# A change to a kernel

A Trainium2 kernel in raw Bass. Each change is traced through the code before it is run; then its result is given, and at the end why.

## The inputs

From the reference program:

~~~python
kernel_name = 'mk_adj_ffn_d1_adj_r2_2ec9cd'
~~~

The reference program's inputs, by name, type and shape:

~~~text
x: float32 [4096, 128]
adj: int32 [4096, 4096]
L0_gnn_inlayer2: float32 [4096, 128]
L0_gnn_W: float32 [128, 128]
L0_gnn_b: float32 [128]
L0_gnn_w1: float32 [128]
L0_gnn_b1: float32 [1]
L0_gnn_w2: float32 [128]
L0_gnn_b2: float32 [1]
L0_ffn_gate_w: float32 [128, 8]
L0_ffn_gate_b: float32 [8]
L0_ffn_W1: float32 [8, 128, 256]
L0_ffn_b1: float32 [8, 256]
L0_ffn_W2: float32 [8, 256, 128]
L0_ffn_b2: float32 [8, 128]
~~~

## The kernel

This version passes the check below. Parts that the changes do not touch are left out, as marked.

~~~python
from contextlib import ExitStack
import concourse.bass as bass
from concourse import mybir
P = 128
ALU = mybir.AluOpType
ACT = mybir.ActivationFunctionType
F32 = mybir.dt.float32
F16 = mybir.dt.float16
U8 = mybir.dt.uint8
U32 = mybir.dt.uint32
I32 = mybir.dt.int32
AX_X = mybir.AxisListType.X
# ... lines 13 to 16 left out
X_SCALE = 1024.0
W_SCALE = 256.0
C_SCALE = 64.0
ROUND = 2.0 ** 23
def gnn_moe_kernel(nc, x, adj, in2, gnn_w, gnn_b, gnn_w1, gnn_b1, gnn_w2, gnn_b2,
                   gate_w, gate_b, W1, b1, W2, b2, sorted_x, choice_y, out):
    N, D = x.shape
    E, _, H = W1.shape
    NK = N // P
    ST = 512
    NS = N // ST
    TS = ST // P
# ... lines 29 to 37 left out
    FC = H // P
    LAG = 2
    RW = D + 4
    TW = 256
    TP = TW // P
    XR = 12
# ... lines 44 to 54 stand in the diff
        def sb(name, shape, dt=F32):
            return ctx.enter_context(nc.sbuf_tensor(name, shape, dt))
        def sem(name):
            return ctx.enter_context(nc.semaphore(name))
        bank = ctx.enter_context(nc.psum_tensor("bank", [P, 8, 512], F32))
        maskT = sb("maskT", [P, 2, ST // 32, NB, 32, 4], U8)
        mask = sb("mask", [P, SLOTS, PS_, QJ], U8)
        g_row = sb("g_row", [P, N])
        Y = sb("Y", [P, NK, D])
        x2 = sb("x2", [P, NK, D])
        share1 = sb("share1", [P, N])
        rows = sb("rows", [P, NK, RW])
        share3 = sb("share3", [P, N])
# ... lines 68 to 73 left out
        row_id = rows[:, :, D].bitcast(I32)
# ... lines 75 to 128 left out
        b1T = sb("b1T", [P, E * FC])
        b2hl = sb("b2hl", [2, E * D], F16)
        upper = sb("upper", [2, 1])
        lower = sb("lower", [2, 1])
        ones16 = sb("ones16", [P, P], F16)
        scale16 = sb("scale16", [2, P], F16)
# ... lines 135 to 139 left out
        expert = sb("expert", [1, NT], I32)
# ... lines 141 to 145 left out
        xt = carve(XR * TP * RW).rearrange("p (r s w) -> p r s w", r=XR, s=TP)
        xt16 = xt.bitcast(F16)
        xt_id = xt.bitcast(I32)
        xtT = carve(2 * TW).bitcast(F16).rearrange("p (r v t) -> p r v t", r=2, v=2)
        h = carve(2 * FC * TW).rearrange("p (r f t) -> p r f t", r=2, f=FC)
        hh = carve(HR * FC * TW // 2).bitcast(F16).rearrange("p (r f t) -> p r f t", r=HR, f=FC)
        hl = carve(HR * FC * TW // 2).bitcast(F16).rearrange("p (r f t) -> p r f t", r=HR, f=FC)
# ... lines 153 to 159 stand in the diff
        lg = gr[:, 0:256].rearrange("p (n e) -> p n e", e=E)
        pr = gr[:, 256:512].rearrange("p (n e) -> p n e", e=E)
        code = gr[:, 512:768].rearrange("p (n e) -> p n e", e=E)
        sel1 = gr[:, 768:1024].rearrange("p (n e) -> p n e", e=E)
        sel2 = gr[:, 1024:1280].rearrange("p (n e) -> p n e", e=E)
        sels = gr[:, 768:1280].rearrange("p (v n e) -> p v n e", v=2, e=E)
        rowv = gr[:, 1280:1280 + 6 * NK].rearrange("p (v n) -> p v n", v=6)
        sel16 = gr[:, 1472:1600].bitcast(F16).rearrange("p (n e) -> p n e", e=E)
        place = gr[:, 1600:1856].rearrange("p (n e) -> p n e", e=E)
# ... lines 169 to 175 stand in the diff
        tend = gr[:, 2640:2648]
        cw = gr[:, 2960:2960 + (NK - HEAD * TS) * E].rearrange("p (n e) -> p n e", e=E)
        tile_e = gr[0:1, 2900:2900 + NT]
        past = gr[0:1, 2648:2648 + NT * E].rearrange("p (t e) -> p t e", e=E)
# ... lines 180 to 186 stand in the diff
        small_in = sem("small_in")
        late_in = sem("late_in")
# ... lines 189 to 196 left out
        dve_const = sem("dve_const")
        brep_done = sem("brep_done")
# ... lines 199 to 204 stand in the diff
        filled = sem("filled")
        g_copied = sem("g_copied")
# ... lines 207 to 224 left out
        wsplit = sem("wsplit")
# ... lines 226 to 229 left out
        dve_step = sem("dve_step")
# ... lines 231 to 233 left out
        oT_copied = sem("oT_copied")
        n_ready = sem("n_ready")
        post_step = sem("post_step")
# ... lines 237 to 244 left out
        x2_kept = sem("x2_kept")
# ... lines 246 to 251 left out
        xtc_ready = sem("xtc_ready")
# ... lines 253 to 257 left out
        cw_ready = sem("cw_ready")
        expert_ready = sem("expert_ready")
        ids_moved = sem("ids_moved")
        sorted_in = [sem(f"sorted_in{v}") for v in range(2)]
        xt_in = [sem(f"xt_in{i}") for i in range(XR)]
# ... lines 263 to 265 left out
        gelu_done = sem("gelu_done")
# ... lines 267 to 269 left out
        y_done = sem("y_done")
        y_out = [sem(f"y_out{i}") for i in range(YR)]
        dh_ready = sem("dh_ready")
        dgelu_done = sem("dgelu_done")
        dhigh_done = sem("dhigh_done")
        dlow_done = sem("dlow_done")
# ... lines 276 to 282 stand in the diff
        def need(eng, s, v):
            if not (isinstance(v, int) and v <= 0):
                eng.wait_ge(s, v)
# ... lines 286 to 289 left out
        adj_v = adj.rearrange("(t s i) (q j) -> t q i s j", s=ST // 32, i=32, q=Q)
        out_v = out.rearrange("(n t p) d -> n p t d", t=TS, p=P)
        sums = bank[:, 5:8:2, :].rearrange("p b (t c) -> p b t c", c=256)
        ROWS = (1, 2, 5, 6, 7, 4)
# ... lines 294 to 302 stand in the diff
            half = NK // 2
            sp.dma_start(W_sb[:], gnn_w).then_inc(small_in, 16)
            for v, src in enumerate((gnn_w1, gnn_w2)):
                sp.dma_start(w_col[:, v:v + 1], src.rearrange("(p a) -> p a", a=1)).then_inc(small_in, 16)
            for n in range(2):
                part = slice(n * half, (n + 1) * half)
                sp.dma_start(in2_j[:, part], by_k(in2)[:, part]).then_inc(in2_in[n], 16)
            sp.wait_ge(f1row_ready, NB)
            sp.dma_start(x2[:], x.rearrange("(n p) d -> p n d", p=P)).then_inc(xn_in, 16)
            sp.wait_ge(c_used, NK)
            sp.wait_ge(y_rows, NK + 1)
            sp.wait_ge(S_ready, 1)
# ... lines 315 to 327 stand in the diff
                        sp.wait_ge(s_in, 16 * HEAD * TS)
                    sp.wait_ge(turned, NS * NP)
                if t >= XR:
# ... lines 331 to 346 stand in the diff
            for s in range(HEAD + 1, NS):
                store_dense(s)
            sp.wait_ge(out_done, 16 * NS)
        @block.gpsimd
        def _(pool):
            pool.memset(lower[:], 1.0).then_inc(pool_step, 1)
# ... lines 353 to 389 left out
            def split(raw, hi, lo, done):
                n, splits[0] = splits[0], splits[0] + 1
                pool.tensor_scalar(raw, raw, W_SCALE, None, ALU.mult).then_inc(w_step, 1)
# ... lines 393 to 395 left out
                pool.tensor_tensor(lo, raw, hi, ALU.subtract).then_inc(done, 1)
# ... lines 397 to 409 left out
            pool.iota(row_id, [[P, NK]], base=0, channel_multiplier=1)
            pool.iota(tile_i[:], [[1, NT]], base=0, channel_multiplier=0).then_inc(pool_step, 1)
            pool.wait_ge(pool_step, 10)
# ... lines 413 to 430 stand in the diff
                                   ALU.subtract).then_inc(xlp_ready, 1)
            def place_row(v, n):
                pool.indirect_dma_start(out=sorted_x, out_offset=bass.IndirectOffsetOnAxis(ap=slot_i[:, v, n:n + 1].bitcast(U32), axis=0),
                                        in_=rows[:, n], in_offset=None).then_inc(sorted_in[v], 16)
# ... lines 435 to 441 stand in the diff
                for i in range(TP):
                    pool.indirect_dma_start(out=choice_y, out_offset=bass.IndirectOffsetOnAxis(ap=xt_id[:, t % XR, i, D:D + 1].bitcast(U32), axis=0),
                                            in_=y_sb[:, t % YR, i], in_offset=None).then_inc(y_out[t % YR], 16)
            for s in range(4, NS):
# ... lines 446 to 452 stand in the diff
                    pool.iota(fill[:, :, D].bitcast(I32), [[P, YR * TP]], base=2 * N, channel_multiplier=1).then_inc(fill_made, 1)
            low_rows(4)
# ... lines 455 to 462 left out
            pool.wait_ge(xs_ready, NS)
            pool.tensor_copy(x2[:, (NS - 1) * TS:NS * TS, :], xs[:]).then_inc(x2_kept, 1)
            for t in range(NT):
                place_choice(t)
# ... lines 467 to 478 stand in the diff
        @block.scalar
        def _(act):
# ... lines 481 to 486 left out
            for n, (dst, src) in enumerate(small):
                if len(src.shape) == 3:
                    src = src.rearrange("p a e -> p (a e)")
                act.dma_start(dst, src).then_inc(small_in if n < 1 else late_in, 16)
            act.wait_ge(dve_const, 1)
            in2T_t = in2T.rearrange("d (b e q a1 a0) -> d a0 e q b a1", a0=8, e=4, q=Q, b=NB)
            for b in range(NB):
                act.wait_ge(in2t_ready, b + 1)
                act.activation(in2T_t[:, b], bank[:, TURN[b % 4], :].rearrange("p (e q b a) -> p e q b a", e=4, q=Q, b=NB),
                               ACT.Copy).then_inc(in2t_act, 1)
            act.wait_ge(b1_ready, 1)
            act.activation(b1T[:], bank[:, 3, 0:E * FC], ACT.Copy).then_inc(b1_copied, 1)
            act.wait_ge(mv1_ready, 1)
            act.activation(sd1[:], mv1[:, :, 1], ACT.Sqrt, bias=eps[:]).then_inc(sd1_ready, 1)
            def normed(k0, k1):
                for k in range(k0, k1):
                    act.activation(xin[:, k], x_j[:, k], ACT.Identity, bias=nmrs[:, k:k + 1],
                                   scale=rs1[:, k:k + 1]).then_inc(xin_made, 1)
# ... lines 505 to 509 left out
            def g_part(b):
                act.wait_ge(f1row_ready, b + 1)
                act.activation(g_row[:, ST * b:ST * b + ST], bank[:, ROWS[b % len(ROWS)], :],
                               ACT.Exp, bias=bias_g[:], scale=STEEP).then_inc(grow_ready, 1)
            g_part(0)
            normed(NK // 2, NK)
            def post_a(s, par):
                act.wait_ge(c_used, s * NK + NK)
                act.activation(oT[:], bank[:, par, :], ACT.Copy).then_inc(oT_copied, 1)
            def post_b(s):
                act.wait_ge(xs_ready, s + 1)
                act.activation(x2[:, bass.ds(s * TS, TS), :], xs[:], ACT.Copy).then_inc(x2_kept, 1)
            def post_std(s):
                act.wait_ge(mv2_ready, s + 1)
                act.activation(sd2[:], mv2[:, :, 1], ACT.Sqrt, bias=eps2[:], scale=X_SCALE ** -2).then_inc(sd2_ready, 1)
            def post_c(s):
                if s < NS - 1:
                    act.wait_ge(x2_kept, s + 1)
# ... lines 528 to 530 left out
                for t in range(TS):
                    ins = act.activation(xn2[:, t], xs[:, t], ACT.Identity, bias=nmr[:, t:t + 1], scale=rs2[:, t:t + 1])
                ins.then_inc(xn2_ready, 1)
                act.wait_ge(xn2_ready, s + 1)
                act.activation(rows16[:, s * TS:s * TS + TS, 0:D], xn2[:], ACT.Copy).then_inc(xtok_ready, 1)
            def post_d(s):
                act.wait_ge(xt_ready, s + 1)
                if s == HEAD + 1:
                    act.wait_ge(filled, 48)
                act.activation(xT_of(s).rearrange("p v t -> p (v t)"), bank[:, 5, :].bitcast(F16), ACT.Copy).then_inc(xtc_ready, 1)
            def route_exp(r):
                n0, n1 = GROUP[r]
                act.wait_ge(lgd_ready, r + 1)
                act.activation(pr[:, n0:n1], lg[:, n0:n1], ACT.Exp).then_inc(pr_ready, 1)
            def supertile(s, first=False, last=False):
                par = s % 2
                for p in range(STEPS):
                    if first:
                        for k in range(AHEAD + 4 * p, min(AHEAD + 4 * p + 4, NK)):
                            act.activation(Y[:, k, 0:D - 1], x_j[:, k, 0:D - 1], ACT.Identity, bias=nmru[:, k:k + 1],
# ... lines 551 to 558 stand in the diff
                        post_std(s - 1)
                    if p == 4 and not first:
                        post_c(s - 1)
                    if p == 5 and not first:
                        post_d(s - 1)
                    if p == 1 and s == 2:
# ... lines 565 to 570 stand in the diff
                g_part(b)
# ... lines 572 to 621 stand in the diff
            steps = [0, 0]
            def link(ins):
# ... lines 624 to 632 left out
            dve.tensor_scalar(b_rep, ones[:], b_col[:], None, ALU.mult).then_inc(brep_done, 1)
            dve.wait_ge(gc_done, 1)
            dve.tensor_copy(G12[:], bank[:, 4, 0:4]).then_inc(g_copied, 1)
# ... lines 636 to 652 left out
            for n in range(2):
                dve.wait_ge(xj_in[n], 64)
                last = stats(n * B1, (n + 1) * B1)
# ... lines 656 to 696 left out
            POST = 3
            def post_0(s):
                dve.wait_ge(oT_copied, s + 1)
                dve.tensor_scalar(empty[:], oT[:], 0.0, None, ALU.is_equal).then_inc(empty_ready, 1)
            def post_a(s):
                dve.wait_ge(n_ready, s + 1)
                dve.reciprocal(rinv[:].rearrange("p (b t) -> p b t", b=2), sums[:, :, :, D]).then_inc(rinv_ready, 1)
            def post_sum(s):
                dve.wait_ge(rinv_ready, s + 1)
                for t in range(TS):
                    own = x2[:, s * TS + t] if isinstance(s, int) else x2[:, bass.ds(s * TS + t, 1), :].squeeze(1)
                    ins = dve.scalar_tensor_tensor(xs[:, t], sums[:, t // 2, t % 2, 0:D], rinv[:, t:t + 1],
                                                   own, ALU.mult, ALU.add)
                ins.then_inc(xs_ready, 1)
            def post_b(s, n):
                if n == 0:
                    dve.wait_ge(xs_ready, s + 1)
                    for t in range(TS):
                        ins = dve.bn_stats(st2[:, t], xs[:, t])
                    ins.then_inc(post_step, 1)
                if n == 1:
                    for t in range(TS):
                        ins = dve.bn_aggr(mv2[:, t], st2[:, t])
                    ins.then_inc(mv2_ready, 1)
                if n == 2:
                    dve.wait_ge(sd2_ready, s + 1)
                    dve.reciprocal(rs2[:], sd2[:]).then_inc(post_step, 1)
                if n == 3:
                    dve.scalar_tensor_tensor(nmr[:], mv2[:, :, 0], -1.0, rs2[:], ALU.mult, ALU.mult).then_inc(nmr_ready, 1)
# ... lines 726 to 738 left out
            def route_a(r):
                n0, n1 = GROUP[r]
                dve.wait_ge(lg_kept, n1 // TS)
                L = lg[:, n0:n1, :]
                link(dve.tensor_reduce(rowv[:, 0, n0:n1], L, AX_X, ALU.max))
                tt(L, L, rowv[:, 0, n0:n1].unsqueeze(2).to_broadcast([P, n1 - n0, E]), ALU.subtract).then_inc(lgd_ready, 1)
            def route_b(r):
                n0, n1 = GROUP[r]
                g = n1 - n0
                L, Pr, code_, s1, s2 = (t[:, n0:n1, :] for t in (lg, pr, code, sel1, sel2))
                row = lambda v: rowv[:, v, n0:n1]
                tok = lambda v: row(v).unsqueeze(2).to_broadcast([P, g, E])
# ... lines 751 to 757 left out
                for chosen, t, top in ((s1, Pr, 4), (s2, L, 5)):
# ... lines 759 to 770 left out
                    if chosen is s1:
                        yield
                        dve.wait_ge(dve_step, done)
                        done = mark(dve.scalar_tensor_tensor(L, s1, -2.0, Pr, ALU.mult, ALU.add))
                        yield
                        dve.wait_ge(dve_step, done)
# ... lines 777 to 783 stand in the diff
                    dve.wait_ge(dve_step, done)
# ... lines 785 to 797 stand in the diff
                done = mark(dve.tensor_scalar(tcount, bank[:, 4, ST - E:ST], 1.0 / TW, 0.5 - 0.5 / TW, ALU.mult, ALU.add))
                yield
                dve.wait_ge(dve_step, done)
                done = mark(dve.tensor_scalar(tcount, tcount, ROUND, -ROUND, ALU.add, ALU.add))
# ... lines 802 to 821 left out
                dve.tensor_scalar(slot_i[:, :, n0:n1], slot[:, :, n0:n1], 0.0, None,
                                  ALU.add).then_inc(slot_ready, 1)
# ... lines 824 to 830 left out
                dve.wait_ge(dve_step, done)
                dve.tensor_scalar(expert[:], tile_e, float(E - 1), None,
# ... lines 833 to 839 stand in the diff
                    if k == 0:
                        dve.wait_ge(turned, (s + 1) * NP)
                    if k == 0:
                        dve.wait_ge(grow_ready, 1 if first else NB)
# ... lines 844 to 849 stand in the diff
                        at[:, par, :, k // 4, k % 4, :], ALU.max, ALU.min).then_inc(c_ready, 1)
                    if s == 1 and k == 2:
# ... lines 852 to 868 left out
                    if s == 2 and 16 <= k < 24:
# ... lines 870 to 874 left out
                        dve.wait_ge(whi_made, v + 1)
# ... lines 876 to 885 stand in the diff
                link(dve.tensor_reduce(all_rows[:], bank[:, 3, :].rearrange("p (e d) -> p d e", d=D), AX_X, ALU.add))
                link(dve.tensor_scalar(all_rows[:], all_rows[:], ident[:, D - 1:D], None, ALU.mult))
                link(dve.tensor_copy(all_h[:, 0:D], all_rows[:]))
# ... lines 889 to 900 stand in the diff
                dve.tensor_scalar(hh[:, t % HR], h[:, t % 2], C_SCALE, None, ALU.mult).then_inc(hh_done, 1)
            def low(t):
                dve.wait_ge(hh_done, t + 1)
# ... lines 904 to 955 stand in the diff
            pe.wait_ge(brep_done, 1)
            mm(bank[:, 4, 0:2], W_sb[:], w_col[:], start=True, stop=True)
            mm(bank[:, 4, 2:4], b_rep, w_col[:], start=True, stop=True).then_inc(gc_done, 1)
# ... lines 959 to 990 left out
            def post_a(s):
                pe.wait_ge(all_ready, 1)
                pe.wait_ge(oT_copied, s + 1)
                for t in range(TS):
                    mm(sums[:, t // 2, t % 2, 0:D + 1], oT[:, P * t:P * t + P], back[:, 0:D + 1], start=True, stop=False)
                    if t == 0:
                        pe.wait_ge(empty_ready, s + 1)
                    mm(sums[:, t // 2, t % 2, 0:D + 1], empty[:, P * t:P * t + P], all_h[:], start=False, stop=False)
                    ins = mm(sums[:, t // 2, t % 2, 0:D + 1], empty[:, P * t:P * t + P], all_l[:], start=False, stop=True)
                ins.then_inc(n_ready, 1)
            def post_b(s):
                if s < HEAD + 1:
                    pe.wait_ge(xlp_ready, s + 1)
                else:
                    pe.wait_ge(xld_ready, s - HEAD)
                dst = bank[:, 5, :].bitcast(F16)
                for v in range(2):
                    for t in range(TS):
                        col = v * ST + P * t
                        ins = pe.transpose(dst[:, col:col + P], rows16[:, s * TS + t, v * D:v * D + D], ident16[:])
                ins.then_inc(xt_ready, 1)
            def post_c(s):
                pe.wait_ge(gate_split, 1)
                pe.wait_ge(xtc_ready, s + 1)
                for t in range(TS):
                    dst = bank[:, 7, 2 * E * t:2 * E * t + 2 * E]
# ... lines 1017 to 1019 left out
            def rank():
                n0, g = 0, HEAD * TS
# ... lines 1022 to 1031 left out
            def supertile(s, first=False, last=False):
                par = s % 2
                for k in range(NK):
                    if first:
                        pe.wait_ge(y_rows, k + 2)
                    pe.wait_ge(c_ready, s * NK + k + 1)
                    mm(bank[:, par, :], Y[:, k], c[:, k % CR], start=(k == 0), stop=(k == NK - 1)).then_inc(c_used, 1)
# ... lines 1039 to 1044 left out
                    if not first and k == 4:
                        post_a(s - 1)
                    if not first and k == 24:
# ... lines 1048 to 1054 stand in the diff
                row_sum(n)
# ... lines 1056 to 1068 stand in the diff
                        ins = pe.transpose(dst[:, col:col + P], xt16[:, t % XR, i, v * D:v * D + D], ident16[:])
# ... lines 1070 to 1119 stand in the diff
                for t in range(TS):
                    for f in range(FC):
                        y, wh, wl = dst[:, D * t:D * t + D], w2hl[:, FC * e + f, 0], w2hl[:, FC * e + f, 1]
                        hh_, hl_ = (w[:, r, f, P * t:P * t + P] for w in (hdh, hdl))
                        mm(y, hh_, wh, start=False, stop=False)
# ... lines 1125 to 1153 stand in the diff
    import numpy as np
    import concourse.bacc as bacc
# ... lines 1156 to 1158 left out
    for name in _INS:
        a = np.ascontiguousarray(inputs[name])
        arrays[f"in_{name}"] = a
        args.append(nc.dram_tensor(f"in_{name}", a.shape, mybir.dt.from_np(a.dtype), kind="ExternalInput").ap())
# ... lines 1163 to 1169 left out
~~~

## The check

Each version is built for the chip and then run in the instruction-level simulator with its race detector on. The run must end, and the outputs must be finite and agree with the reference within bounds. A version can fail by a data race, a semaphore race, a deadlock, NaN or inf, wrong values, a read of memory that it has not written, or a refusal by the build. The simulator fills memory that was never written with NaN and refuses most reads of bytes that still belong to an earlier tile.

## Change 1, to the kernel above

~~~diff
--- before.py
+++ after.py
@@ -44,11 +44,14 @@
     YR = 12
     HR = 3
     HRD = 3
+    GR = 3
     HEAD = 5
-    GROUP = ((0, HEAD * TS), (HEAD * TS, NK))
+    GROUP = ((0, HEAD * TS), (HEAD * TS, HEAD * TS + TS), (HEAD * TS + TS, NK))
     NT = (2 * HEAD * ST + E * (TW - 1)) // TW
     STEPS_D = [(s, e) for s in range(HEAD, NS) for e in range(E)]
     ND = len(STEPS_D)
+    ITEMS = [("dense", j) for j in range(E)] + [("tile", t) for t in range(NT)] + [("dense", j) for j in range(E, ND)]
+    FIRST = E
     assert D == P and NS % 2 == 0 and FC == 2 and SLOTS == 2 * NP and TP == 2
     assert sorted_x.shape == (NT * TW, RW) and choice_y.shape == (2 * N + YR * TP * P, D)
     with ExitStack() as ctx:
@@ -153,7 +156,7 @@
         y_sb = Y[:].rearrange("p k d -> p (k d)")[:, 0:YR * TP * D].rearrange("p (r s d) -> p r s d", r=YR, s=TP)
         at32 = maskT[:].rearrange("p a b c d e -> p (a b c d e)").bitcast(F32)
         yin = at32[:, 0:HEAD * 2 * ST].rearrange("p (s v t d) -> p s v t d", s=HEAD, v=2, t=TS)
-        hd = g_row[:, 0:2 * FC * ST].rearrange("p (r f t) -> p r f t", r=2, f=FC)
+        hd = g_row[:, 0:GR * FC * ST].rearrange("p (r f t) -> p r f t", r=GR, f=FC)
         hdh, hdl = (at32[:, HEAD * 2 * ST + v * HRD * FC * ST // 2:HEAD * 2 * ST + (v + 1) * HRD * FC * ST // 2].bitcast(F16).rearrange(
             "p (r f t) -> p r f t", r=HRD, f=FC) for v in range(2))
         gr = share1[:, :]
@@ -169,7 +172,7 @@
         picked = gr[:, 1856:2368].rearrange("p (v n e) -> p v n e", v=2, e=E)
         slot = gr[:, 2368:2432].rearrange("p (v n) -> p v n", v=2)
         slot_i = gr[:, 2432:2496].bitcast(I32).rearrange("p (v n) -> p v n", v=2)
-        share = gr[:, 2496:2560].rearrange("p (v n) -> p v n", v=2)
+        share = rows[:, 0:HEAD * TS, D + 1:D + 3].rearrange("p n v -> p v n")
         tcount = gr[:, 2560:2568]
         tprod = gr[:, 2568:2632].rearrange("p (a b) -> p a b", a=E)
         tbase = gr[:, 2632:2640]
@@ -180,7 +183,8 @@
         fill = share3[:, 0:YR * TP * RW].rearrange("p (n w) -> p n w", w=RW)
         xTd = [share3[:, w:w + ST].bitcast(F16).rearrange("p (v t) -> p v t", v=2) for w in (YR * TP * RW, 0, ST)]
         xT_of = lambda s: xT[:] if s < HEAD else xTd[s - HEAD]
-        b2_raw = gr[0:2, 3072:3072 + E * D]
+        b2_raw = gr[0:1, 3072:3072 + E * D]
+        b2_low = gr[0:1, 2048:2048 + E * D // 2].bitcast(F16)
         xin = in2_j
         in2T = x2[:, :, :].rearrange("p k d -> p (k d)")
         b_rep = c[:, 2, 2 * P:3 * P]
@@ -199,6 +203,8 @@
         gc_done = sem("gc_done")
         S_step = sem("S_step")
         b2_in = sem("b2_in")
+        b2_hi = sem("b2_hi")
+        b2_lo = sem("b2_lo")
         b2_split = sem("b2_split")
         ranks_const = sem("ranks_const")
         fill_made = sem("fill_made")
@@ -276,7 +282,6 @@
         d2_done = sem("d2_done")
         dadded = sem("dadded")
         yin_in = [sem(f"yin_in{i}") for i in range(HEAD)]
-        weighed = sem("weighed")
         first_added = sem("first_added")
         out_added = sem("out_added")
         out_done = sem("out_done")
@@ -294,9 +299,10 @@
         AHEAD = 8
         TURN = (0, 1, 2, 5)
         HB = (2, 4)
+        TX = 5
         YB = (6, 1)
-        HD = ((2, 3), (4, 5))
-        STD, LOGIT, EXP = 2, 7, 9
+        HD = ((2, 3), (4, 0))
+        CHOOSE = 12
         block = ctx.enter_context(nc.Block())
         @block.sync
         def _(sp):
@@ -315,13 +321,17 @@
             sp.wait_ge(adj_in[0], 64)
             sp.dma_start(w1raw, W1.rearrange("e d f -> d e f")).then_inc(w_in, 16)
             sp.dma_start(w2raw, W2.rearrange("e (c f) d -> f (e c) d", c=FC)).then_inc(w_in, 16)
-            for i in range(2):
-                sp.dma_start(b2_raw[i:i + 1], b2.rearrange("(a e) d -> a (e d)", a=1)).then_inc(b2_in, 16)
+            sp.dma_start(b2_raw, b2.rearrange("(a e) d -> a (e d)", a=1)).then_inc(b2_in, 16)
+            sp.wait_ge(b2_lo, 1)
+            sp.dma_start(b2hl[1:2], b2_low).then_inc(b2_split, 16)
             sp.wait_ge(fill_made, 1)
             sorted_p = sorted_x.rearrange("(n p) w -> p n w", p=P)
             for n0 in range(0, NT * TP, YR * TP):
                 n1 = min(n0 + YR * TP, NT * TP)
                 sp.dma_start(sorted_p[:, n0:n1], fill[:, 0:n1 - n0]).then_inc(filled, 16)
+            def store_dense(s):
+                sp.wait_ge(dadded, (s - HEAD + 1) * E)
+                sp.dma_start(out_v[s], x2[:, s * TS:s * TS + TS, :]).then_inc(out_done, 16)
             for t in range(NT):
                 if t == 0:
                     for s_in in sorted_in:
@@ -331,16 +341,14 @@
                     sp.wait_ge(y_out[(t - XR) % YR], 16 * TP * ((t - XR) // YR + 1))
                 sp.dma_start(xt[:, t % XR].rearrange("p s w -> p (s w)"),
                              sorted_x[TW * t:TW * t + TW].rearrange("(p s) w -> p (s w)", s=TP)).then_inc(xt_in[t % XR], 16)
+                if t == XR:
+                    store_dense(HEAD)
             choice_v = choice_y[0:2 * N].rearrange("(v n t p) d -> n v p t d", v=2, t=TS, p=P)
             for t in range(NT - YR, NT):
                 sp.wait_ge(y_out[t % YR], 16 * TP * (t // YR + 1))
             for s in range(HEAD):
                 for v in range(2):
                     sp.dma_start(yin[:, s, v], choice_v[s, v]).then_inc(yin_in[s], 16)
-            def store_dense(s):
-                sp.wait_ge(dadded, (s - HEAD + 1) * E)
-                sp.dma_start(out_v[s], x2[:, s * TS:s * TS + TS, :]).then_inc(out_done, 16)
-            store_dense(HEAD)
             for s in range(HEAD):
                 sp.wait_ge(out_added, s + 1)
                 sp.dma_start(out_v[s], x2[:, s * TS:s * TS + TS, :]).then_inc(out_done, 16)
@@ -413,18 +421,6 @@
             pool.tensor_copy(before16[:], before32[:])
             pool.tensor_copy(tile_no[:], tile_i[:]).then_inc(ranks_const, 1)
             load_adj(3, 1)
-            def split_b2():
-                pool.wait_ge(b2_in, 32)
-                pool.tensor_scalar(b2_raw, b2_raw, W_SCALE, None, ALU.mult).then_inc(S_step, 1)
-                pool.wait_ge(S_step, 1)
-                pool.tensor_copy(b2hl[:], b2_raw).then_inc(S_step, 1)
-                pool.wait_ge(S_step, 2)
-                pool.tensor_tensor(b2_raw, b2_raw, b2hl[:], ALU.subtract).then_inc(S_step, 1)
-                pool.wait_ge(S_step, 3)
-                pool.tensor_scalar(b2_raw, b2_raw, lower[:], None, ALU.mult)
-                pool.tensor_scalar(b2hl[:], b2hl[:], upper[:], None, ALU.mult).then_inc(S_step, 1)
-                pool.wait_ge(S_step, 4)
-                pool.tensor_tensor(b2hl[:], b2_raw, b2hl[:], ALU.add).then_inc(b2_split, 1)
             def low_rows(s):
                 pool.wait_ge(xtok_ready, s + 1)
                 pool.tensor_tensor(rows16[:, s * TS:s * TS + TS, D:2 * D], xn2[:], rows16[:, s * TS:s * TS + TS, 0:D],
@@ -435,7 +431,8 @@
             def second_ids():
                 n1 = GROUP[0][1]
                 pool.wait_ge(sorted_in[0], 16 * n1)
-                pool.tensor_scalar(row_id[:, 0:n1], row_id[:, 0:n1], float(N), None, ALU.add).then_inc(ids_moved, 1)
+                pool.tensor_scalar(row_id[:, 0:n1], row_id[:, 0:n1], float(N), None, ALU.add)
+                pool.tensor_copy(share[:, 0], share[:, 1]).then_inc(ids_moved, 1)
                 pool.wait_ge(ids_moved, 1)
             def place_choice(t):
                 pool.wait_ge(y_done, t + 1)
@@ -446,7 +443,6 @@
                 low_rows(s - 4)
                 load_adj(s, s % 2)
                 if s == 5:
-                    split_b2()
                     pool.wait_ge(wsplit, 2)
                     pool.memset(fill, 0.0).then_inc(pool_step, 1)
                     pool.wait_ge(pool_step, 11)
@@ -467,12 +463,6 @@
             for s in range(HEAD):
                 part = slice(s * TS, s * TS + TS)
                 pool.wait_ge(yin_in[s], 32)
-                for v in range(2):
-                    for i in range(TS):
-                        ins = pool.tensor_scalar(yin[:, s, v, i], yin[:, s, v, i], share[:, v, s * TS + i:s * TS + i + 1], None,
-                                                 ALU.mult)
-                ins.then_inc(weighed, 1)
-                pool.wait_ge(weighed, s + 1)
                 pool.tensor_tensor(yin[:, s, 0], yin[:, s, 0], yin[:, s, 1], ALU.add).then_inc(first_added, 1)
                 pool.wait_ge(first_added, s + 1)
                 pool.tensor_tensor(x2[:, part], x2[:, part], yin[:, s, 0], ALU.add).then_inc(out_added, 1)
@@ -551,8 +541,8 @@
                                            scale=ru[:, k:k + 1]).then_inc(y_rows, 1)
                     if p == 0 and not first:
                         post_a(s - 1, 1 - par)
-                    if p == 0 and s == HEAD + 1:
-                        route_exp(0)
+                    if p == 0 and s > HEAD:
+                        route_exp(s - HEAD - 1)
                     if p == 2 and not first:
                         post_b(s - 1)
                     if p == 3 and not first:
@@ -565,6 +555,8 @@
                         act.wait_ge(w_in, 32)
                         act.activation(w1h[:], w1raw, ACT.Copy, scale=W_SCALE).then_inc(whi_made, 1)
                         act.activation(w2hl[:, :, 0, :], w2raw, ACT.Copy, scale=W_SCALE).then_inc(whi_made, 1)
+                        act.wait_ge(b2_in, 16)
+                        act.activation(b2hl[0:1], b2_raw, ACT.Copy, scale=W_SCALE).then_inc(b2_hi, 1)
             act.wait_ge(y_rows, AHEAD + 1)
             supertile(0, first=True)
             for b in range(1, NB):
@@ -572,50 +564,50 @@
             for s in range(1, NS):
                 supertile(s)
             post_a(NS - 1, 1)
-            act.wait_ge(expert_ready, 1)
             experts = []
             def copy_x(t):
                 act.wait_ge(turned_x, t + 1)
                 need(act, h_ready, t - 1)
-                act.activation(xtT[:, t % 2].rearrange("p v t -> p (v t)"), bank[:, 0, 0:TW].bitcast(F16),
+                act.activation(xtT[:, t % 2].rearrange("p v t -> p (v t)"), bank[:, TX, 0:TW].bitcast(F16),
                                ACT.Copy).then_inc(xtT_ready, 1)
             def gelu(t):
                 act.wait_ge(h_ready, t + 1)
                 need(act, hl_done, t - 1)
                 for f in range(FC):
-                    ins = act.activation(h[:, t % 2, f], bank[:, HB[t % 2], TW * f:TW * f + TW], ACT.Gelu,
+                    ins = act.activation(h[:, t % 2, f], bank[:, HB[(FIRST + t) % 2], TW * f:TW * f + TW], ACT.Gelu,
                                          bias=b1T[:, bass.ds(experts[t] * FC + f, 1)], scale=1.0 / (X_SCALE * W_SCALE))
                 ins.then_inc(gelu_done, 1)
             def gelu_dense(j):
+                e = STEPS_D[j][1]
                 for f in range(FC):
                     act.wait_ge(dh_ready, FC * j + f + 1)
-                    need(act, dlow_done, j - 1)
-                    act.activation(hd[:, j % 2, f], bank[:, HD[j % 2][f], :], ACT.Gelu,
-                                   bias=b1T[:, FC * STEPS_D[j][1] + f:FC * STEPS_D[j][1] + f + 1],
-                                   scale=1.0 / (X_SCALE * W_SCALE)).then_inc(dgelu_done, 1)
+                    need(act, dlow_done, j + 1 - GR)
+                    act.activation(hd[:, j % GR, f], bank[:, HD[ITEMS.index(("dense", j)) % 2][f], :], ACT.Gelu,
+                                   bias=b1T[:, FC * e + f:FC * e + f + 1], scale=1.0 / (X_SCALE * W_SCALE)).then_inc(dgelu_done, 1)
             def high_dense(j):
                 act.wait_ge(dgelu_done, FC * (j + 1))
                 need(act, d2_done, j + 1 - HRD)
-                act.activation(hdh[:, j % HRD], hd[:, j % 2], ACT.Copy, scale=C_SCALE).then_inc(dhigh_done, 1)
-            for t in range(NT):
-                experts.append(act.value_load(expert[0:1, t:t + 1], min_val=0, max_val=E - 1))
-                if t == 0:
-                    copy_x(0)
-                if t + 1 < NT:
-                    copy_x(t + 1)
-                gelu(t)
-                if t == STD:
+                act.activation(hdh[:, j % HRD], hd[:, j % GR], ACT.Copy, scale=C_SCALE).then_inc(dhigh_done, 1)
+            for i, (kind, m) in enumerate(ITEMS):
+                if i + 1 < len(ITEMS) and ITEMS[i + 1] == ("tile", 0):
+                    act.wait_ge(expert_ready, 1)
+                if i + 1 < len(ITEMS) and ITEMS[i + 1][0] == "tile":
+                    copy_x(ITEMS[i + 1][1])
+                if kind == "tile":
+                    experts.append(act.value_load(expert[0:1, m:m + 1], min_val=0, max_val=E - 1))
+                    gelu(m)
+                else:
+                    gelu_dense(m)
+                if i > 0 and ITEMS[i - 1][0] == "dense":
+                    high_dense(ITEMS[i - 1][1])
+                if i == 2:
                     post_std(NS - 1)
-                if t == STD + 2:
+                if i == 3:
                     post_c(NS - 1)
-                if t == STD + 4:
+                if i == 6:
                     post_d(NS - 1)
-                if t == EXP:
-                    route_exp(1)
-            for j in range(ND):
-                gelu_dense(j)
-                if j > 0:
-                    high_dense(j - 1)
+                if i == CHOOSE:
+                    route_exp(2)
             high_dense(ND - 1)
         @block.vector
         def _(dve):
@@ -777,7 +769,7 @@
                         done = mark(dve.tensor_reduce(row(5), L, AX_X, ALU.max))
                 yield
                 dve.wait_ge(dve_step, done)
-                if r == 1:
+                if r > 0:
                     dve.reciprocal(row(0), row(1))
                     done = mark(tt(s1, s1, s2, ALU.add))
                     yield
@@ -785,13 +777,13 @@
                     done = mark(tt(Pr, Pr, s1, ALU.mult))
                     yield
                     dve.wait_ge(dve_step, done)
-                    dve.scalar_tensor_tensor(cw, Pr, 1.0 / (C_SCALE * W_SCALE), tok(0), ALU.mult, ALU.mult).then_inc(cw_ready, 1)
+                    dve.scalar_tensor_tensor(cw[:, n0 - HEAD * TS:n1 - HEAD * TS], Pr, 1.0 / (C_SCALE * W_SCALE), tok(0), ALU.mult, ALU.mult).then_inc(cw_ready, 1)
                     return
                 tt(sel16[:, n0:n1, :], s1, s2, ALU.add).then_inc(sel_ready, 1)
                 done = mark(dve.reciprocal(row(0), row(1)))
                 yield
                 dve.wait_ge(dve_step, done)
-                dve.scalar_tensor_tensor(share[:, :, n0:n1], rowv[:, 4:6, n0:n1], 1.0 / (C_SCALE * W_SCALE),
+                dve.scalar_tensor_tensor(share, rowv[:, 4:6, n0:n1], 1.0 / (C_SCALE * W_SCALE),
                                          row(0).unsqueeze(1).to_broadcast([P, 2, g]), ALU.mult, ALU.mult)
                 yield
                 dve.wait_ge(rank_ready, r + 1)
@@ -833,7 +825,7 @@
                                   ALU.min).then_inc(expert_ready, 1)
             BN = (12, 13, 17, 18)
             TURNS = (15, 20, 24, 28)
-            routers = [route_b(r) for r in range(2)]
+            routers = [route_b(r) for r in range(3)]
             def supertile(s, first=False, last=False):
                 par = s % 2
                 for k in range(NK):
@@ -844,6 +836,8 @@
                     need(dve, c_used, s * NK + k - CR + 1)
                     if not first and k in (BN[1], BN[3]):
                         dve.wait_ge(post_step, (s - 1) * POST + (1 if k == BN[1] else 2))
+                    if s == HEAD + 1 and (4 <= k < 10 or k >= 13):
+                        next(routers[0], None)
                     dve.scalar_tensor_tensor(
                         c[:, k % CR].rearrange("p (s i) -> p s i", i=32),
                         g_row[:, s * ST:s * ST + ST].rearrange("p (s i) -> p s i", i=32), r_col[:, k:k + 1],
@@ -876,10 +870,17 @@
                         ins = dve.scalar_tensor_tensor(lo, raw, W_SCALE, hi, ALU.mult, ALU.subtract)
                         if k % 4 == 3:
                             ins.then_inc(wsplit, 1)
-                    if s == HEAD + 1 and k == 1:
+                    if s == 2 and k == 24:
+                        dve.wait_ge(b2_hi, 1)
+                        dve.scalar_tensor_tensor(b2_low, b2_raw, W_SCALE, b2hl[0:1], ALU.mult, ALU.subtract).then_inc(b2_lo, 1)
+                    if s == HEAD + 1 and k == 0:
                         route_a(0)
-                    if s == HEAD + 1 and (6 <= k < 19 or k >= 23) or last:
+                    if s == HEAD + 1 and (3 <= k < 10 or k >= 13):
                         next(routers[0], None)
+                    if last and k == 0:
+                        route_a(1)
+                    if last and k >= 5:
+                        next(routers[1], None)
             def mean_rows():
                 dve.wait_ge(S_ready, 1)
                 dve.wait_ge(pool_const, 1)
@@ -889,12 +890,6 @@
                 dve.tensor_tensor(all_l[:, 0:D], all_rows[:], all_h[:, 0:D], ALU.subtract).then_inc(all_ready, 1)
             for s in range(NS):
                 supertile(s, first=(s == 0), last=(s == NS - 1))
-            post_0(NS - 1)
-            post_a(NS - 1)
-            post_sum(NS - 1)
-            post_b(NS - 1, 0)
-            dve.wait_ge(post_step, (NS - 1) * POST + 1)
-            post_b(NS - 1, 1)
             def high(t):
                 dve.wait_ge(gelu_done, t + 1)
                 need(dve, ffn2_done, t + 1 - HR)
@@ -904,52 +899,65 @@
                 dve.scalar_tensor_tensor(hl[:, t % HR], h[:, t % 2], C_SCALE, hh[:, t % HR], ALU.mult,
                                          ALU.subtract).then_inc(hl_done, 1)
             def evict(t):
-                both = bank[:, YB[t % 2], :].rearrange("p (s v d) -> p s d v", s=TP, v=2)
                 dve.wait_ge(ffn2_done, t + 1)
                 need(dve, y_out[t % YR], 16 * TP * (t // YR))
-                dve.tensor_reduce(y_sb[:, t % YR], both, AX_X, ALU.add).then_inc(y_done, 1)
+                for i in range(TP):
+                    ins = dve.tensor_scalar(y_sb[:, t % YR, i], bank[:, YB[(FIRST + t) % 2], D * i:D * i + D],
+                                            xt[:, t % XR, i, D + 1:D + 2], None, ALU.mult)
+                ins.then_inc(y_done, 1)
             def low_dense(j):
                 dve.wait_ge(dhigh_done, j + 1)
-                dve.scalar_tensor_tensor(hdl[:, j % HRD], hd[:, j % 2], C_SCALE, hdh[:, j % HRD], ALU.mult,
+                dve.scalar_tensor_tensor(hdl[:, j % HRD], hd[:, j % GR], C_SCALE, hdh[:, j % HRD], ALU.mult,
                                          ALU.subtract).then_inc(dlow_done, 1)
             def add_dense(j):
                 s, e = STEPS_D[j]
                 dve.wait_ge(d2_done, j + 1)
                 need(dve, dadded, j)
+                if j % E == 0:
+                    dve.wait_ge(cw_ready, 1 if j == 0 else 2)
+                    dve.wait_ge(x2_kept, s + 1)
                 for i in range(TS):
                     n = s * TS + i
-                    ins = dve.scalar_tensor_tensor(x2[:, n], bank[:, YB[j % 2], D * i:D * i + D],
+                    ins = dve.scalar_tensor_tensor(x2[:, n], bank[:, YB[ITEMS.index(("dense", j)) % 2], D * i:D * i + D],
                                                    cw[:, n - HEAD * TS, e:e + 1], x2[:, n], ALU.mult, ALU.add)
                 ins.then_inc(dadded, 1)
-            for t in range(NT):
-                high(t)
-                if t >= LAG:
-                    evict(t - LAG)
-                low(t)
-                if t == STD + 1:
+            def finish(item):
+                if item[0] == "tile":
+                    evict(item[1])
+                else:
+                    add_dense(item[1])
+            post_0(NS - 1)
+            for i, (kind, m) in enumerate(ITEMS):
+                if i == 1:
+                    post_a(NS - 1)
+                    post_sum(NS - 1)
+                    post_b(NS - 1, 0)
+                if i > 0 and ITEMS[i - 1][0] == "dense":
+                    low_dense(ITEMS[i - 1][1])
+                if i == 1:
+                    dve.wait_ge(post_step, (NS - 1) * POST + 1)
+                    post_b(NS - 1, 1)
+                if kind == "tile":
+                    high(m)
+                if i >= LAG:
+                    finish(ITEMS[i - LAG])
+                if kind == "tile":
+                    low(m)
+                if i == 3:
                     post_b(NS - 1, 2)
                     dve.wait_ge(post_step, (NS - 1) * POST + 2)
                     post_b(NS - 1, 3)
-                if t == STD + 2:
+                if i == 4:
                     post_c(NS - 1)
-                if t == LOGIT + 1:
+                if i == 8:
                     post_d(NS - 1)
-                if t == EXP:
-                    route_a(1)
-                if t > EXP:
-                    next(routers[1], None)
-            dve.wait_ge(cw_ready, 1)
-            dve.wait_ge(x2_kept, NS)
-            for j in range(ND):
-                if j > 0:
-                    low_dense(j - 1)
-                if j < LAG:
-                    evict(NT - LAG + j)
-                else:
-                    add_dense(j - LAG)
+                if i == CHOOSE:
+                    route_a(2)
+                if i > CHOOSE:
+                    next(routers[2], None)
             low_dense(ND - 1)
-            for j in range(ND - LAG, ND):
-                add_dense(j)
+            for item in ITEMS[-LAG:]:
+                finish(item)
         @block.tensor
         def _(pe):
             mm = pe.matmul
@@ -1048,7 +1056,7 @@
                         post_b(s - 1)
                     if not first and k == 27:
                         post_c(s - 1)
-                    if s == HEAD + 1 and k == 20:
+                    if s == HEAD + 1 and k == 11:
                         rank()
             pe.wait_ge(b1_copied, 1)
             for n in range(4):
@@ -1056,13 +1064,15 @@
             for s in range(NS):
                 supertile(s, first=(s == 0), last=(s == NS - 1))
             pe.wait_ge(wsplit, 2)
-            pe.wait_ge(b2_split, 1)
-            pe.wait_ge(expert_ready, 1)
+            pe.wait_ge(b2_split, 16)
+            pe.wait_ge(b2_hi, 1)
             experts = []
             def turn_x(t):
                 pe.wait_ge(xt_in[t % XR], 16 * (t // XR + 1))
+                if t == 0:
+                    pe.wait_ge(xtc_ready, NS)
                 need(pe, xtT_ready, t)
-                dst = bank[:, 0, 0:TW].bitcast(F16)
+                dst = bank[:, TX, 0:TW].bitcast(F16)
                 for v in range(2):
                     for i in range(TP):
                         col = v * TW + P * i
@@ -1070,50 +1080,62 @@
                 ins.then_inc(turned_x, 1)
             w1h_, w1l_, w2_, b2_ = (w.rearrange("p a b -> p (a b)") for w in
                                     (w1h[:], w1l[:], w2hl[:].rearrange("p c v d -> p c (v d)"), b2hl[:].unsqueeze(1)))
-            def ffn1(t):
+            def gelu_of(item):
+                if item[0] == "tile":
+                    pe.wait_ge(gelu_done, item[1] + 1)
+                else:
+                    pe.wait_ge(dgelu_done, FC * (item[1] + 1))
+            def added(item):
+                if item[0] == "tile":
+                    pe.wait_ge(y_done, item[1] + 1)
+                else:
+                    pe.wait_ge(dadded, item[1] + 1)
+            def ffn1(i, t):
                 e = experts[t]
                 pe.wait_ge(xtT_ready, t + 1)
-                need(pe, gelu_done, t - 1)
+                if i >= 2:
+                    gelu_of(ITEMS[i - 2])
                 for f in range(FC):
-                    dst = bank[:, HB[t % 2], TW * f:TW * f + TW]
+                    dst = bank[:, HB[i % 2], TW * f:TW * f + TW]
                     wh, wl = (w[:, bass.ds(e * H + P * f, P)] for w in (w1h_, w1l_))
                     mm(dst, wh, xtT[:, t % 2, 0], start=(f == 0), stop=False)
                     mm(dst, wh, xtT[:, t % 2, 1], start=False, stop=False)
                     ins = mm(dst, wl, xtT[:, t % 2, 0], start=False, stop=(f == 1))
                 ins.then_inc(h_ready, 1)
-            def ffn2(t):
+            def ffn2(i, t):
                 e, r = experts[t], t % HR
-                dst = bank[:, YB[t % 2], :].rearrange("p (s v d) -> p s (v d)", s=TP, v=2)
-                if t == 1:
-                    pe.wait_ge(oT_copied, NS)
-                need(pe, y_done, t - 1)
+                dst = bank[:, YB[i % 2], 0:TP * D]
+                if i >= 2:
+                    added(ITEMS[i - 2])
                 pe.wait_ge(hl_done, t + 1)
+                mm(dst.rearrange("p (s d) -> p s d", d=D), scale16[:],
+                   b2_[:, bass.ds(e * D, D)].unsqueeze(1).to_broadcast([2, TP, D]), start=True, stop=False)
                 for f in range(FC):
-                    w2 = w2_[:, bass.ds(e * (FC * 2 * D) + f * 2 * D, 2 * D)]
-                    w2h = w2_[:, bass.ds(e * (FC * 2 * D) + f * 2 * D, D)]
-                    for i in range(TP):
-                        mm(dst[:, i], hh[:, r, f, P * i:P * i + P], w2, start=(f == 0 and i == 0), stop=False)
-                        mm(dst[:, i, 0:D], hl[:, r, f, P * i:P * i + P], w2h, start=False, stop=False)
-                ins = mm(dst[:, :, 0:D], scale16[:], b2_[:, bass.ds(e * D, D)].unsqueeze(1).to_broadcast([2, TP, D]),
-                         start=False, stop=True)
+                    w2h, w2l = (w2_[:, bass.ds(e * (FC * 2 * D) + (2 * f + v) * D, D)] for v in range(2))
+                    for k in range(TP):
+                        y = dst[:, D * k:D * k + D]
+                        hh_, hl_ = (w[:, r, f, P * k:P * k + P] for w in (hh, hl))
+                        mm(y, hh_, w2h, start=False, stop=False)
+                        mm(y, hh_, w2l, start=False, stop=False)
+                        ins = mm(y, hl_, w2h, start=False, stop=(f == FC - 1 and k == TP - 1))
                 ins.then_inc(ffn2_done, 1)
-            def ffn1_dense(j):
+            def ffn1_dense(i, j):
                 s, e = STEPS_D[j]
-                if j < 2:
-                    pe.wait_ge(gelu_done, NT)
-                need(pe, dgelu_done, FC * (j - 1))
+                if i >= 2:
+                    gelu_of(ITEMS[i - 2])
                 for f in range(FC):
                     wh, wl = w1h[:, e, P * f:P * f + P], w1l[:, e, P * f:P * f + P]
-                    dst, x = bank[:, HD[j % 2][f], :], xT_of(s)
+                    dst, x = bank[:, HD[i % 2][f], :], xT_of(s)
                     mm(dst, wh, x[:, 0], start=True, stop=False)
                     mm(dst, wh, x[:, 1], start=False, stop=False)
                     mm(dst, wl, x[:, 0], start=False, stop=True).then_inc(dh_ready, 1)
-            def ffn2_dense(j):
+            def ffn2_dense(i, j):
                 e, r = STEPS_D[j][1], j % HRD
-                dst = bank[:, YB[j % 2], :]
-                if j < 2:
-                    pe.wait_ge(y_done, NT)
-                need(pe, dadded, j - 1)
+                dst = bank[:, YB[i % 2], :]
+                if i >= 2:
+                    added(ITEMS[i - 2])
+                if i == 1:
+                    pe.wait_ge(oT_copied, NS)
                 pe.wait_ge(dlow_done, j + 1)
                 mm(dst.rearrange("p (t d) -> p t d", d=D), scale16[:],
                    b2hl[:, e * D:e * D + D].unsqueeze(1).to_broadcast([2, TS, D]), start=True, stop=False)
@@ -1125,29 +1147,33 @@
                         mm(y, hh_, wl, start=False, stop=False)
                         ins = mm(y, hl_, wh, start=False, stop=(t == TS - 1 and f == FC - 1))
                 ins.then_inc(d2_done, 1)
-            for t in range(NT):
-                experts.append(pe.value_load(expert[0:1, t:t + 1], min_val=0, max_val=E - 1))
-                if t == 0:
-                    turn_x(0)
-                if t + 1 < NT:
-                    turn_x(t + 1)
-                ffn1(t)
-                if t >= LAG:
-                    ffn2(t - LAG)
-                if t == 0:
+            def second(i):
+                kind, m = ITEMS[i]
+                if kind == "tile":
+                    ffn2(i, m)
+                else:
+                    ffn2_dense(i, m)
+            for i, (kind, m) in enumerate(ITEMS):
+                if i + 1 < len(ITEMS) and ITEMS[i + 1][0] == "tile":
+                    t = ITEMS[i + 1][1]
+                    if t == 0:
+                        pe.wait_ge(expert_ready, 1)
+                    experts.append(pe.value_load(expert[0:1, t:t + 1], min_val=0, max_val=E - 1))
+                    turn_x(t)
+                if kind == "tile":
+                    ffn1(i, m)
+                else:
+                    ffn1_dense(i, m)
+                if i == 0:
                     post_a(NS - 1)
-                if t == STD + 3:
+                if i >= LAG:
+                    second(i - LAG)
+                if i == 5:
                     post_b(NS - 1)
-                if t == LOGIT:
+                if i == 6:
                     post_c(NS - 1)
-            for j in range(ND):
-                ffn1_dense(j)
-                if j < LAG:
-                    ffn2(NT - LAG + j)
-                else:
-                    ffn2_dense(j - LAG)
-            for j in range(ND - LAG, ND):
-                ffn2_dense(j)
+            for i in range(len(ITEMS) - LAG, len(ITEMS)):
+                second(i)
 _INS = ["x", "adj", "L0_gnn_inlayer2", "L0_gnn_W", "L0_gnn_b", "L0_gnn_w1", "L0_gnn_b1", "L0_gnn_w2", "L0_gnn_b2",
         "L0_ffn_gate_w", "L0_ffn_gate_b", "L0_ffn_W1", "L0_ffn_b1", "L0_ffn_W2", "L0_ffn_b2"]
 def kernel(**inputs):
~~~

### Trace

**Step 1, inventory of the diff.**
- Constants: GR=3, three GROUPs, ITEMS, FIRST; `hd` grows to three slots in `g_row`.
- `share` moves into `rows[:, 0:HEAD*TS, D+1:D+3]`. `b2_raw` shrinks to one row. `b2_low` is new at `gr[0:1, 2048:...]`.
- Semaphores: `b2_hi` and `b2_lo` added, `weighed` removed, `b2_split` now raised 16 by a DMA.
- Banks: TX=5, HD=((2,3),(4,0)).
- SP: one b2 load, a DMA `b2_low` to `b2hl[1:2]`, `store_dense(HEAD)` at t == XR.
- Pool: `split_b2` and weighing removed; `second_ids` copies share.
- ACT: b2 high part at s == 2; merged item loop.
- DVE: three routers, new `next` positions, b2 low part, weighted `evict`, merged loop.
- PE: rank at k == 11, merged loop, `ffn2` bias first with plain halves.

**Step 2, numbers.** `lg` takes 256 columns as (n e) and `rowv` takes 6*NK = 192, so NK=32, E=8, N=4096, NS=8, TS=4. NT = (5120+2040)//256 = 27 and ND = 24. ITEMS is 8 dense (s=5), tiles 0 to 26 at indices 8 to 34, then 16 dense at 35 to 50. `hd` takes 3*2*512 = 3072 of 4096 columns. `hdh` and `hdl` end at 5120+3072 = 8192 floats, the size of `maskT`.

**Step 3, does `hd` overwrite a live `g_row`?** ACT writes `hd` after `dh_ready`, which PE raises after consuming the last `c_ready`. DVE raised that after its last `g_row` read. The slot reuse waits for `dlow_done >= j-2`, which covers the slot's previous owner j-3. Closed.

**Step 4, banks.**
- i=0 writes 2 and 3; i=1 writes 4 and 0. Bank 0 last held supertile 6, copied before PE passed `oT_copied` 7.
- Bank 4 held rank data, read by DVE in routers[0] before it raised the s=7 `c_ready` values, provided that generator is done by then.
- Bank 1 holds supertile 7; `ffn2_dense` at i == 1 waits for `oT_copied` NS.
- Bank 5: `turn_x(0)` runs at i=7 and waits for `xtc_ready` NS. ACT raises the eighth in `post_d(7)` at i=6, after PE's `post_b(7)` at i=5.
- HB, HD and YB all go by item parity; `gelu_of(ITEMS[i-2])` and `added(ITEMS[i-2])` guard each reuse.

**Step 5, do the routers deadlock with rank?** In s=6 the nexts are k=3 (1) and k=4 to 9 (2 each), so 13 by k=9, then none until 13. The old code also made 13, at k=6 to 18, before rank at k=20. The passing code could not have met the `rank_ready` wait within those 13, or c for k=20 would never come. So the 13 new ones do not block c for k=11 either. The r=1 router ended within 17 nexts (t=10 to 26), and `sel16` is two segments before that end, hence at most the 15th, reached at k=13. PE has then used k=0 to 11, and DVE may reach k=11+CR. `c[:, 2, ...]` shows CR at least 3. That closes it.

**Step 6, does routers[0] finish?** The old total was 22 in s=6 plus 32 in s=7; the new one is 26+25 = 51. The yields between the printed parts are left out, so the margin cannot be counted. Routers[1] gets 27 in s=7 against at most 17; routers[2] runs from i=13, and `cw_ready` 2 is first needed at i=37, 24 nexts later. `route_a` now runs at k == 0; where `post_d` on DVE is called is left out.

**Step 7, the weights in rows.** DVE writes share before `slot_i`, whose increment lets Pool place rows. `second_ids` waits for `sorted_in[0]` 16*20 before overwriting, then waits for `ids_moved`. `evict` reads `xt` column D+1, ordered through `xt_in`, PE and `ffn2_done`; reload waits for `y_out`. Padding rows carry zero weight from `fill`. The matmul on the right operands still sums hh*w2h + hh*w2l + hl*w2h + bias. The values hold.

**Step 8, b2 arithmetic.** ACT writes the high half at scale 256 after `b2_in` 16. DVE at s=2, k=24 waits for `b2_hi` and writes raw*256 - high into `b2_low`. SP waits for `b2_lo`, then issues `sp.dma_start(b2hl[1:2], b2_low).then_inc(b2_split, 16)`. PE waits for `b2_split` 16 and `b2_hi`. The operand gets both rows before use.

**Step 9, who writes the bytes of `b2_low` next?** `b2_low` spans E*D//2 = 512 floats: partition 0, columns 2048 to 2559. `picked` spans 1856 to 2367, `slot` 2368 to 2431 and `slot_i` 2432 to 2495, all partitions. So the DMA's source lies under all three. In s=6 DVE executes the printed `dve.tensor_scalar(slot_i[:, :, n0:n1], ...)` with n0:n1 = 0:20, writing columns 2432 to 2451 and 2464 to 2483 on partition 0.

Is the DMA's read finished by an ordered event? The only completion signal is `b2_split`. Its printed wait stands on PE after every supertile, hence after DVE's s=6 writes. `b2_lo` precedes the read and cannot close it.

**Step 10, any indirect order?** SP issues the fill DMAs next, but their `filled` does not cover the earlier DMA: the Trainium skill's DMA page says completion is not FIFO per issuing engine, and only the full semaphore count tells that a transfer is done. Besides, ACT's `filled` wait is in `post_d(5)` after PE's k=24 transposes, and gives DVE's `slot_i` write no edge. `fill_made` comes from Pool and says nothing of SP's read. The old low half was computed in place in columns 3072 and up, without a DMA read under `slot_i`. The left-out lines are unchanged, and the printed ones hold no DVE wait on `b2_split`. A write-after-read pair is left without an edge.

**Step 11, the rest.** `x2_kept` s+1 = 6 comes from ACT's sixth increment; Pool's eighth follows `xs_ready` 8, so no mixing. `store_dense(HEAD)` at t=12 needs `dadded` 8, reached at DVE i=9, before tile 13 is wanted. `dadded` on the same `x2` block precedes the store. No cycle appears.

**Step 12, forecast.** The item pipeline, banks and weights close. The one open place is the SP DMA reading `b2_low` while DVE later writes `picked`, `slot` and `slot_i` over it with no wait on `b2_split`. The long distance from s=2 to s=6 would keep values right, so a detector that goes by ordering should report a data race before any wrong value shows. The unseen generator length is a lesser risk.

Verdict before the run: it fails with a data race (chance of passing: 36 in 100).

### Result

The version failed with a data race.

~~~text
RaceCondition: Single-core race (core 0)
WRITE(share1) without proper synchronization with prior op READ(share1) that updates b2_split to 16, but this WRITE only waited on b2_split >= 0. The prior op is SDMA packets on HWDGE queue of SP (qSPDynamicHW) engines 0,1,2,3,4,5,6,7,8,9,10,11,12,13,14,15 (#8 on engine 0).
Prior Instruction I-67 :  SP DMACopy wait:S[b2_lo]>=1 out=[dt.float16@b2hl_set+1024:[[1024, 1], [64, 16], [1, 64]]] in=[dt.float16@share1_set+4096:[[8192, 1], [64, 16], [1, 64]]] queue=qSPDynamicHW mode=Copy oob_is_err=True cce_op=AluOpType.bypass single_packet=False ant_dge_precooked=False  update:S[b2_split]+=16
Current Instruction I-2680 : DVE TensorTensor wait:S[dve_step]>=30 out=[dt.float32@share1_set+1856:[[4096, 128], [256, 2], [1, 160]]] in=[dt.float32@share1_set+768:[[4096, 128], [256, 2], [1, 160]], dt.float32@share1_set+1600:[[4096, 128], [0, 2], [1, 160]]] op=AluOpType.mult  update:S[dve_step]++1
~~~

## Trying a fix

Step 9 found this fault. I-67 is the `sp.dma_start(b2hl[1:2], b2_low)` it names; byte offset 4096 of the fp16 source matches column 2048. I-2680 is the DVE product written from column 1856, the `picked` range, before `slot_i`. DVE needs `b2_split` at 16 before either.

~~~diff
--- before.py
+++ after.py
@@ -875,4 +875,5 @@
                         dve.scalar_tensor_tensor(b2_low, b2_raw, W_SCALE, b2hl[0:1], ALU.mult, ALU.subtract).then_inc(b2_lo, 1)
                     if s == HEAD + 1 and k == 0:
+                        dve.wait_ge(b2_split, 16)
                         route_a(0)
                     if s == HEAD + 1 and (3 <= k < 10 or k >= 13):
~~~

The wait stands before the first `next(routers[0], None)` at k == 3, so every DVE write to `picked`, `slot` and `slot_i` follows the full completion of the DMA's read. SP issues that DMA after `b2_lo`, raised at s == 2, so no cycle arises. The remaining risk is a second fault behind this one: whether 51 steps finish `routers[0]`, whose length is partly left out, or a race in the merged item loop. Chance of passing: 80 in 100.

The patched version passed the check.

The run confirms that `dve.wait_ge(b2_split, 16)` cures the race, and that the generator lengths and merged loop hold in the simulator; the patched version was not run on a chip. It gives up DVE running past k == 0 of s=6 before the transfer ends; the wait could stand before the k == 3 `next`. "byte offset 4096 of the fp16 source" is false: the offset counts fp16 elements, which is column 2048.

## Why change 1 failed

An engine's write over a DMA's source must be ordered after the DMA's read, as it is after a wait for the DMA's full completion count. The rule is the message's ("only waited on b2_split >= 0"). Before the change `split_b2` worked in place on Pool, so no DMA read b2's low half from these bytes.

On a chip the edge is equally missing, but the DMA is issued after s=2 and overwritten in s=6, so actual corruption is unclear (not run).

The trace in hindsight. The forecast was right. Step 9 decided it, by laying the columns of `b2_low` over the router's tiles and finding the only wait on PE. It followed the `slot_i` write, while the message reports the `picked` multiply, whose line is left out.

Step 10 is false in "ACT's `filled` wait is in `post_d(5)`": the code has `if s == HEAD + 1`, which is `post_d(6)`, run in supertile 7. The conclusion stands, since that is later still than the router in s=6. Its clause that `filled` "does not cover the earlier DMA" is false for the read. Within one ring a later packet's write comes after an earlier packet's read; the message puts the `b2_low` DMA on engines 0 to 15, and each fill DMA spans 128 partitions and so uses the same 16. The full count of `filled` would therefore cover that read, but no printed DVE wait takes it before the `picked` write.

Steps 5 and 6 rest partly on left-out yields and the unseen CR. The patched version keeps those `next` positions, which settles the doubt about generator length for the simulator.

To carry over. When a change makes an on-chip buffer the source of a DMA, list every later writer of those bytes, and check that each is ordered after the end of the DMA's read, most simply by its own full completion count, and not merely after the semaphore that started it.
